# A change to a kernel

A Trainium2 kernel in Tile. Each change is traced through the code before it is run; then its result is given, and at the end why.

## The kernel

This version passes the check below.

~~~python
import math
from contextlib import ExitStack
import concourse.bass as bass
import concourse.tile as tile
from concourse import mybir
from concourse.bass import ts
from concourse.masks import make_identity
from concourse._compat import with_exitstack
F32 = mybir.dt.float32
AF = mybir.ActivationFunctionType
ALU = mybir.AluOpType
AX = mybir.AxisListType
EPS = 1e-5
NEG = 1e30
AHEAD = 14
@with_exitstack
def kernel_body(
    ctx: ExitStack,
    tc: tile.TileContext,
    x: bass.AP,
    mem: bass.AP,
    mask: bass.AP,
    factors: bass.AP,
    bias: bass.AP,
    out: bass.AP,
):
    nc = tc.nc
    P = 128
    B, S, D = x.shape
    M = mem.shape[1]
    R = factors.shape[0]
    NK = D // P
    NH = D // 512
    NT = B * S // P
    TPB = S // P
    RH = R // 2
    SCALE = 1.0 / math.sqrt(D)
    ISR = 1.0 / math.sqrt(R)
    xf = x.flatten_outer_dims()
    of = out.flatten_outer_dims()
    const = ctx.enter_context(tc.tile_pool(name="const", bufs=1))
    xpool = ctx.enter_context(tc.tile_pool(name="xpool", bufs=AHEAD + 6))
    fpool = ctx.enter_context(tc.tile_pool(name="fpool", bufs=3))
    work = ctx.enter_context(tc.tile_pool(name="work", bufs=2))
    small = ctx.enter_context(tc.tile_pool(name="small", bufs=4))
    ps_t = ctx.enter_context(tc.tile_pool(name="ps_t", bufs=2, space=bass.MemoryType.PSUM))
    ps_s = ctx.enter_context(tc.tile_pool(name="ps_s", bufs=2, space=bass.MemoryType.PSUM))
    ps_m = ctx.enter_context(tc.tile_pool(name="ps_m", bufs=4, space=bass.MemoryType.PSUM))
    ident = const.tile([P, P], F32, name="ident")
    make_identity(nc, ident)
    neghalf = const.tile([P, 1], F32, name="neghalf")
    nc.gpsimd.memset(neghalf, -0.5)
    mask_raw = const.tile([P, B, M], mask.dtype, name="mask_raw")
    nc.scalar.dma_start(
        mask_raw.rearrange("p b m -> p (b m)"),
        mask.rearrange("b m -> (b m)").partition_broadcast(P),
    )
    maskf = const.tile([P, B, M], F32, name="maskf")
    nc.vector.tensor_copy(maskf, mask_raw)
    valid = const.tile([P, B], F32, name="valid")
    nc.vector.tensor_reduce(valid, maskf, AX.X, ALU.max)
    nc.vector.tensor_scalar(maskf, maskf, NEG, -NEG, ALU.mult, ALU.add)
    bias_bc = const.tile([P, D], F32, name="bias_bc")
    nc.scalar.dma_start(bias_bc, bias.partition_broadcast(P))
    w = const.tile([P, NK, D], F32, name="w")
    fview = factors.rearrange("r (k p) e -> k p r e", p=P)
    def add_factors(step: int):
        k, half = divmod(step, 2)
        f = fpool.tile([P, RH, D], F32, tag="f", name=f"f_{step}")
        nc.sync.dma_start(f, fview[k, :, half * RH : (half + 1) * RH, :])
        if half == 0:
            nc.vector.tensor_add(w[:, k, :], f[:, 0, :], f[:, 1, :])
            for r in range(2, RH):
                nc.vector.tensor_add(w[:, k, :], w[:, k, :], f[:, r, :])
        else:
            for r in range(1, RH):
                nc.gpsimd.tensor_add(f[:, 0, :], f[:, 0, :], f[:, r, :])
            nc.vector.tensor_add(w[:, k, :], w[:, k, :], f[:, 0, :])
    def load_memory(b: int):
        m = work.tile([M, D], F32, tag="mem", name=f"mem_{b}")
        nc.scalar.dma_start(m, mem[b])
        pt = ps_t.tile([P, NK, M], F32, tag="tp", name=f"pmem_{b}")
        for k in range(NK):
            nc.tensor.transpose(pt[:, k, :], m[:, ts(k, P)], ident[:M, :M])
        mT = work.tile([P, NK, M], F32, tag="memT", name=f"memT_{b}")
        nc.scalar.copy(mT, pt)
        return m, mT
    def normed_transposed(src, name: str):
        stats = small.tile([P, NH, 6], F32, tag="stats", name=f"st_{name}")
        for n in range(NH):
            nc.vector.bn_stats(stats[:, n, :], src[:, ts(n, 512)])
        mv = small.tile([P, 2], F32, tag="mv", name=f"mv_{name}")
        nc.vector.bn_aggr(mv, stats)
        rstd = small.tile([P, 1], F32, tag="rstd", name=f"rs_{name}")
        nc.gpsimd.tensor_scalar_add(rstd, mv[:, 1:2], EPS)
        nc.gpsimd.tensor_tensor(rstd, rstd, neghalf, ALU.pow)
        h = work.tile([P, D], F32, tag="h", name=f"h_{name}")
        nc.vector.tensor_scalar(h, src, mv[:, 0:1], rstd, ALU.subtract, ALU.mult)
        hT = work.tile([P, NK, P], F32, tag="hT", name=f"hT_{name}", bufs=3)
        for g in range(NK // 4):
            pt = ps_t.tile([P, 4, P], F32, tag="tp", name=f"pt_{name}_{g}")
            for j in range(4):
                nc.tensor.transpose(pt[:, j, :], h[:, ts(4 * g + j, P)], ident)
            nc.scalar.copy(hT[:, 4 * g : 4 * g + 4, :], pt)
        return hT
    def attention(i: int, m, mT):
        b = i // TPB
        xt = xpool.tile([P, D], F32, tag="x", name=f"x_{i}")
        nc.sync.dma_start(xt, xf[ts(i, P), :])
        hT = normed_transposed(xt, f"a{i}")
        sc = ps_s.tile([P, M], F32, tag="s", name=f"sc_{i}")
        for k in range(NK):
            nc.tensor.matmul(sc, hT[:, k, :], mT[:, k, :], start=(k == 0), stop=(k == NK - 1))
        s = small.tile([P, M], F32, tag="sm", name=f"sm_{i}")
        nc.vector.scalar_tensor_tensor(s, sc, SCALE, maskf[:, b, :], ALU.mult, ALU.add)
        nmax = small.tile([P, 1], F32, tag="nmax", name=f"nmax_{i}")
        nc.vector.tensor_reduce(nmax, s, AX.X, ALU.max, negate=True)
        e = small.tile([P, M], F32, tag="e", name=f"e_{i}")
        den = small.tile([P, 1], F32, tag="den", name=f"den_{i}")
        nc.scalar.activation(e, s, AF.Exp, bias=nmax, accum_out=den)
        rden = small.tile([P, 1], F32, tag="rden", name=f"rden_{i}")
        nc.vector.reciprocal(rden, den)
        nc.vector.tensor_mul(rden, rden, valid[:, b : b + 1])
        pe = ps_s.tile([M, P], F32, tag="s", name=f"pe_{i}")
        nc.tensor.transpose(pe, e, ident)
        eT = small.tile([M, P], F32, tag="eT", name=f"eT_{i}")
        nc.scalar.copy(eT, pe)
        for n in range(NH):
            ro = ps_m.tile([P, 512], F32, tag="mm", name=f"ro_{i}_{n}")
            nc.tensor.matmul(ro, eT, m[:, ts(n, 512)], start=True, stop=True)
            nc.vector.scalar_tensor_tensor(
                xt[:, ts(n, 512)], ro, rden, xt[:, ts(n, 512)], ALU.mult, ALU.add
            )
        return xt
    def feed_forward(i: int, xt):
        hT = normed_transposed(xt, f"f{i}")
        nc.gpsimd.tensor_add(xt, xt, bias_bc)
        acc = [ps_m.tile([P, 512], F32, tag="mm", name=f"y_{i}_{n}") for n in range(NH)]
        for k in range(NK):
            for n in range(NH):
                nc.tensor.matmul(
                    acc[n], hT[:, k, :], w[:, k, ts(n, 512)], start=(k == 0), stop=(k == NK - 1)
                )
        for n in range(NH):
            nc.vector.scalar_tensor_tensor(
                xt[:, ts(n, 512)], acc[n], ISR, xt[:, ts(n, 512)], ALU.mult, ALU.add
            )
        nc.gpsimd.dma_start(of[ts(i, P), :], xt)
    NSTEP = 2 * NK
    done = 0
    held = {}
    m = mT = None
    for i in range(NT + AHEAD):
        if i < NT:
            if i % TPB == 0:
                m, mT = load_memory(i // TPB)
            held[i] = attention(i, m, mT)
        upto = NSTEP if i + 1 >= AHEAD else min(NSTEP, i + 1)
        while done < upto:
            add_factors(done)
            done += 1
        if i >= AHEAD:
            feed_forward(i - AHEAD, held.pop(i - AHEAD))
_INS = ["x", "ctx_2048", "mask_BxS2_bk0", "L0_ffn_factors", "L0_ffn_bias"]
_OUTS = [((8, 1024, 1024), "float32")]
def kernel(**inputs):
    import numpy as _np
    import concourse.bacc as _bacc
    import concourse.tile as _tile
    from concourse import mybir as _mybir
    from concourse.bass_utils import run_bass_kernel_spmd as _run
    nc = _bacc.Bacc("TRN2", target_bir_lowering=False, num_devices=1)
    arrays, args = {}, []
    for name in _INS:
        a = _np.ascontiguousarray(inputs[name])
        arrays[f"in_{name}_dram"] = a
        args.append(nc.dram_tensor(f"in_{name}_dram", a.shape, _mybir.dt.from_np(a.dtype), kind="ExternalInput").ap())
    for i, (shape, dtype) in enumerate(_OUTS):
        dt = _mybir.dt.from_np(_np.dtype(dtype))
        args.append(nc.dram_tensor(f"out_{i}_dram", shape, dt, kind="ExternalOutput").ap())
    with _tile.TileContext(nc) as tc:
        kernel_body(tc, *args)
    r = _run(nc, [arrays], core_ids=[0])
    got = tuple(r.results[0][f"out_{i}_dram"] for i in range(len(_OUTS)))
    return got[0]
~~~

## The check

Each version is built for the chip and then run in the instruction-level simulator with its race detector on. The run must end, and the outputs must be finite and agree with the reference within bounds. A version can fail by a data race, a semaphore race, a deadlock, NaN or inf, wrong values, a read of memory that it has not written, or a refusal by the build. The simulator fills memory that was never written with NaN and refuses most reads of bytes that still belong to an earlier tile. Tile gives a tile its slot at its first write; tiles of one tag take their slots in the order in which the code first writes them, while other ready work may be reordered; a deadlock over slots is found when the kernel is built. The race detector takes semaphore waits and drains, with what follows from them, as order. Queue order serves between TensorE's matmuls and transposes, except in the row-tile case below; on another engine it does not order a compute instruction's write after an earlier compute instruction's read, whatever the distance. It also counts as data races, when nothing orders them, two engines on one PSUM bank and 32-partition quadrant, reads included; two matmuls from different row tiles of one tiling mode into one bank and quadrant; and two Pool instructions in which different Q7 cores both read or both write the same 16 partitions, the cores being counted from each operand's start partition. A wait on an engine's compute instruction covers its earlier compute instructions. Most reads of SBUF or PSUM bytes last written under another tensor's name are refused, padding included.

## Change 1, to the kernel above

~~~diff
--- before.py
+++ after.py
@@ -12,7 +12,6 @@
 AX = mybir.AxisListType
 EPS = 1e-5
 NEG = 1e30
-AHEAD = 14
 @with_exitstack
 def kernel_body(
     ctx: ExitStack,
@@ -29,138 +28,461 @@
     B, S, D = x.shape
     M = mem.shape[1]
     R = factors.shape[0]
-    NK = D // P
-    NH = D // 512
-    NT = B * S // P
-    TPB = S // P
-    RH = R // 2
-    SCALE = 1.0 / math.sqrt(D)
+    Q = 32
+    NA = P // Q
+    DA = D // NA
+    NC = DA // Q
+    KH = NC // 2
+    H = D // 2
+    G = 4 * P
+    NG = B * S // G
+    GPB = S // G
     ISR = 1.0 / math.sqrt(R)
     xf = x.flatten_outer_dims()
     of = out.flatten_outer_dims()
+    ctx.enter_context(tc.manual_schedule())
     const = ctx.enter_context(tc.tile_pool(name="const", bufs=1))
-    xpool = ctx.enter_context(tc.tile_pool(name="xpool", bufs=AHEAD + 6))
-    fpool = ctx.enter_context(tc.tile_pool(name="fpool", bufs=3))
-    work = ctx.enter_context(tc.tile_pool(name="work", bufs=2))
-    small = ctx.enter_context(tc.tile_pool(name="small", bufs=4))
-    ps_t = ctx.enter_context(tc.tile_pool(name="ps_t", bufs=2, space=bass.MemoryType.PSUM))
-    ps_s = ctx.enter_context(tc.tile_pool(name="ps_s", bufs=2, space=bass.MemoryType.PSUM))
-    ps_m = ctx.enter_context(tc.tile_pool(name="ps_m", bufs=4, space=bass.MemoryType.PSUM))
+    xpool = ctx.enter_context(tc.tile_pool(name="xpool", bufs=12))
+    big = ctx.enter_context(tc.tile_pool(name="big", bufs=9))
+    work = ctx.enter_context(tc.tile_pool(name="work", bufs=1))
+    small = ctx.enter_context(tc.tile_pool(name="small", bufs=3))
+    psum = ctx.enter_context(tc.tile_pool(name="psum", bufs=8, space=bass.MemoryType.PSUM))
+    def bank(name: str):
+        return psum.tile([P, 512], F32, tag="ps", name=name)
+    def big_tile(shape, name: str):
+        return big.tile(shape, F32, tag="big", name=name)
     ident = const.tile([P, P], F32, name="ident")
     make_identity(nc, ident)
-    neghalf = const.tile([P, 1], F32, name="neghalf")
+    neghalf = const.tile([P, 4], F32, name="neghalf")
     nc.gpsimd.memset(neghalf, -0.5)
     mask_raw = const.tile([P, B, M], mask.dtype, name="mask_raw")
+    maskf = const.tile([P, B, M], F32, name="maskf")
+    valid = const.tile([P, B], F32, name="valid")
+    bias_bc = const.tile([P, D], F32, name="bias_bc")
+    st = {}
+    def load_memory(b: int, eng):
+        m = work.tile([P, D], F32, tag="mem", name=f"mem_{b}")
+        eng.dma_start(m[:M], mem[b])
+        eng.dma_start(m[M:], mem[b])
+        st["mem", b] = m
+    def centre_memory(b: int, eng):
+        m = st["mem", b]
+        mc = xpool.tile([P, D], F32, tag="x", name=f"memc_{b}")
+        msum = small.tile([P, 1], F32, tag="msum", name=f"msum_{b}")
+        nc.scalar.activation(mc[:M], m[:M], AF.Copy, accum_out=msum[:M])
+        mneg = small.tile([P, 1], F32, tag="mneg", name=f"mneg_{b}")
+        nc.gpsimd.tensor_scalar_mul(mneg[:M], msum[:M], -1.0 / D)
+        nc.scalar.activation(mc[:M], m[:M], AF.Identity, bias=mneg[:M])
+        mb = work.tile([P, M // Q, DA], F32, tag="memb", name=f"memb_{b}")
+        for a in range(NA):
+            for g in range(M // Q):
+                eng.dma_start(mb[ts(a, Q), g, :], mc[ts(g, Q), ts(a, DA)])
+        st["memb", b] = mb
+    def transpose_memory(b: int):
+        mT = work.tile([P, NC, M], F32, tag="memT", name=f"memT_{b}")
+        mb = st.pop(("memb", b)).rearrange("p g (c i) -> p g c i", i=Q)
+        nc.vector.transpose(mT.rearrange("p c (g j) -> p g c j", j=Q), mb)
+        st["memT", b] = mT
+    def load_blocks(g: int, eng):
+        for h in range(2):
+            xb = big_tile([P, 8, DA], f"xb_{g}_{h}")
+            t0 = g * G + h * 2 * P
+            for a in range(NA):
+                eng.dma_start(
+                    xb[ts(a, Q)],
+                    xf[t0 : t0 + 2 * P, ts(a, DA)].rearrange("(t j) d -> j t d", j=Q),
+                )
+            st["xb", g, h] = xb
+    def load_rows(g: int, eng):
+        for t in range(4):
+            xt = xpool.tile([P, D], F32, tag="x", name=f"x_{g}_{t}")
+            eng.dma_start(xt, xf[ts(4 * g + t, P), :])
+            st["x", g, t] = xt
+    def row_sums(g: int):
+        s1 = small.tile([P, 4], F32, tag="s1", name=f"sum_{g}")
+        junk = work.tile([P, D], F32, tag="junk", name=f"junk_{g}")
+        for t in range(4):
+            nc.scalar.activation(junk, st["x", g, t], AF.Copy, accum_out=s1[:, t : t + 1])
+        nmean = small.tile([P, 4], F32, tag="nmean", name=f"nmean_{g}")
+        nc.gpsimd.tensor_scalar_mul(nmean, s1, -1.0 / D)
+        st["nmean", g] = nmean
+    def row_squares(g: int):
+        nmean = st.pop(("nmean", g))
+        ss = small.tile([P, 4], F32, tag="ss", name=f"ss_{g}")
+        junk = work.tile([P, D], F32, tag="junk", name=f"junk2_{g}")
+        for t in range(4):
+            nc.scalar.activation(
+                junk, st["x", g, t], AF.Square, bias=nmean[:, t : t + 1], accum_out=ss[:, t : t + 1]
+            )
+        rs = small.tile([P, 4], F32, tag="rs", name=f"rs_{g}")
+        nc.gpsimd.tensor_scalar_add(rs, ss, D * EPS)
+        nc.gpsimd.tensor_tensor(rs, rs, neghalf, ALU.pow)
+        st["rs", g] = rs
+    def transpose_blocks(g: int, h: int):
+        xb = st["xb", g, h]
+        flat = xb.rearrange("p t d -> p (t d)")
+        nc.vector.transpose(flat, flat)
+    def scores(g: int):
+        mT = st["memT", g // GPB]
+        ps = bank(f"scT_{g}")
+        for c in range(NC):
+            for h in range(2):
+                nc.tensor.matmul(
+                    ps[ts(h, M), : 2 * P].rearrange("p (t j) -> p t j", j=Q),
+                    mT[:, c, :],
+                    st["xb", g, h][:, :, ts(c, Q)],
+                    start=(c == 0),
+                    stop=(c == NC - 1),
+                )
+        scT = work.tile([P, 2 * P], F32, tag="scT", name=f"scTs_{g}")
+        nc.scalar.copy(scT, ps[:, : 2 * P])
+        st.pop(("xb", g, 0)), st.pop(("xb", g, 1))
+        st["scT", g] = scT
+    def scores_back(g: int):
+        scT = st.pop(("scT", g))
+        ps = bank(f"sc_{g}")
+        for q in range(2):
+            nc.tensor.transpose(ps[:, ts(q, P)], scT[:, ts(q, P)], ident)
+        st["sc", g] = ps
+    def softmax(g: int):
+        b = g // GPB
+        sc = st.pop(("sc", g))[:, : 2 * P].rearrange("p (q h m) -> p q h m", q=2, h=2)
+        rs = st.pop(("rs", g)).rearrange("p (h q) -> p q h", h=2)
+        s = work.tile([P, 2, 2, M], F32, tag="sm", name=f"sm_{g}")
+        nc.vector.tensor_tensor(
+            s, sc, rs.unsqueeze(3).broadcast_to([P, 2, 2, M]), ALU.mult
+        )
+        s4 = s.rearrange("p q h m -> p (q h) m")
+        nc.vector.tensor_tensor(
+            s4, s4, maskf[:, b, :].unsqueeze(1).broadcast_to([P, 4, M]), ALU.add
+        )
+        nmax = small.tile([P, 4], F32, tag="nmax", name=f"nmax_{g}")
+        nc.vector.tensor_reduce(nmax, s4, AX.X, ALU.max, negate=True)
+        e = work.tile([P, 4, M], F32, tag="e", name=f"e_{g}")
+        den = small.tile([P, 4], F32, tag="den", name=f"den_{g}")
+        for k in range(4):
+            nc.scalar.activation(
+                e[:, k], s4[:, k], AF.Exp, bias=nmax[:, k : k + 1], accum_out=den[:, k : k + 1]
+            )
+        st["e", g], st["den", g] = e, den
+    def weights_back(g: int):
+        b = g // GPB
+        e = st.pop(("e", g)).rearrange("p k m -> p (k m)")
+        rden = small.tile([P, 4], F32, tag="rden", name=f"rden_{g}")
+        nc.vector.reciprocal(rden, st.pop(("den", g)))
+        st["rden", g] = rden
+        ps = bank(f"eTp_{g}")
+        for q in range(2):
+            nc.tensor.transpose(ps[:, ts(q, P)], e[:, ts(q, P)], ident)
+        eT = work.tile([P, 2, P], F32, tag="eT", name=f"eT_{g}")
+        nc.scalar.mul(eT.rearrange("p q t -> p (q t)"), ps[:, : 2 * P], valid[:, b : b + 1])
+        st["eT", g] = eT
+    def read_out(g: int, q: int):
+        m = st["mem", g // GPB]
+        eT = st["eT", g]
+        for n in range(2):
+            for h in range(2):
+                ps = bank(f"ro_{g}_{q}_{n}_{h}")
+                nc.tensor.matmul(
+                    ps, eT[ts(h, M), q, :], m[ts(h, M), ts(n, H)], start=True, stop=True
+                )
+                st["ro", g, q, n, h] = ps
+    def residual(g: int, q: int):
+        rden = st["rden", g]
+        for n in range(2):
+            for h in range(2):
+                xt = st["x", g, 2 * h + q][:, ts(n, H)]
+                k = 2 * q + h
+                nc.vector.scalar_tensor_tensor(
+                    xt, st.pop(("ro", g, q, n, h)), rden[:, k : k + 1], xt, ALU.mult, ALU.add
+                )
+    def norm_stats(g: int, q: int):
+        mv = small.tile([P, 2, 2], F32, tag="mv", name=f"mv_{g}_{q}")
+        for h in range(2):
+            xt = st["x", g, 2 * h + q]
+            stats = small.tile([P, 2, 6], F32, tag="stats", name=f"st_{g}_{q}_{h}")
+            for n in range(2):
+                nc.vector.bn_stats(stats[:, n, :], xt[:, ts(n, H)])
+            nc.vector.bn_aggr(mv[:, h, :], stats)
+        rstd = small.tile([P, 2], F32, tag="rstd", name=f"rstd_{g}_{q}")
+        nc.gpsimd.tensor_scalar_add(rstd, mv[:, :, 1], EPS)
+        nc.gpsimd.tensor_tensor(rstd, rstd, neghalf[:, :2], ALU.pow)
+        nb = small.tile([P, 2], F32, tag="nb", name=f"nb_{g}_{q}")
+        nc.gpsimd.tensor_tensor(nb, mv[:, :, 0], rstd, ALU.mult)
+        nc.gpsimd.tensor_scalar_mul(nb, nb, -1.0)
+        st["norm", g, q] = rstd, nb
+    def normalize(g: int, q: int):
+        rstd, nb = st.pop(("norm", g, q))
+        h2 = big_tile([P, 2, D], f"h_{g}_{q}")
+        for h in range(2):
+            nc.scalar.activation(
+                h2[:, h, :],
+                st["x", g, 2 * h + q],
+                AF.Identity,
+                bias=nb[:, h : h + 1],
+                scale=rstd[:, h : h + 1],
+            )
+        st["h", g, q] = h2
+    def add_bias(g: int, q: int):
+        for h in range(2):
+            xt = st["x", g, 2 * h + q]
+            nc.gpsimd.tensor_add(xt, xt, bias_bc)
+    def relayout(g: int, q: int, eng):
+        h2 = st.pop(("h", g, q))
+        hb = big_tile([P, 2, 4, DA], f"hb_{g}_{q}")
+        for t in range(4):
+            for a in range(NA):
+                eng.dma_start(hb[ts(a, Q), :, t, :], h2[ts(t, Q), :, ts(a, DA)])
+        st["hb", g, q] = hb
+    def transpose_rows(g: int, q: int):
+        hb = st.pop(("hb", g, q))
+        hT = big_tile([P, 2, NC, P], f"hT_{g}_{q}")
+        for h in range(2):
+            nc.vector.transpose(
+                hT[:, h].rearrange("p c (t j) -> p t c j", j=Q),
+                hb[:, h].rearrange("p t (c i) -> p t c i", i=Q),
+            )
+        st["hT", g, q] = hT
+    def combine_rows(g: int, q: int, which=(1, 2, 4, 3)):
+        hT = st["hT", g, q]
+        a11, a12 = hT[:, 0, :KH], hT[:, 0, KH:]
+        a21, a22 = hT[:, 1, :KH], hT[:, 1, KH:]
+        if which[0] == 1:
+            s1, s2, s4 = (
+                work.tile([P, KH, P], F32, tag=f"s_{k}", name=f"s{k}_{g}_{q}") for k in (1, 2, 4)
+            )
+            st["ops", g, q] = {
+                1: (a11, "b11"),
+                5: (s1, "t1"),
+                6: (s2, "t2"),
+                3: (s4, "b22"),
+                7: (a21, "t3"),
+                2: (a12, "b21"),
+                4: (a22, "t4"),
+            }
+            st["s", g, q] = s1, s2, s4
+        s1, s2, s4 = st["s", g, q]
+        for k in which:
+            if k == 1:
+                nc.vector.tensor_add(s1, a21, a22)
+            if k == 2:
+                nc.vector.tensor_sub(s2, s1, a11)
+            if k == 4:
+                nc.vector.tensor_sub(s4, a12, s2)
+            if k == 3:
+                nc.vector.tensor_sub(a21, a11, a21)
+    wq = {}
+    UNITS = [(1, "u", True), (5, "v", True), (6, "u", False), (3, "v", False),
+             (7, "u", False), (2, "z", True), (4, "u", False)]
+    GIVES = {1: (0, 0), 5: (1, 1), 6: (0, 1), 3: (0, 1), 7: (1, 1), 2: (0, 0), 4: (1, 0)}
+    def product(g: int, q: int, u: int):
+        p, key, first = UNITS[u]
+        lhs, rhs = st["ops", g, q][p]
+        if first:
+            st["y", g, q, key] = bank(f"y{key}_{g}_{q}")
+        ps = st["y", g, q, key]
+        for c in range(KH):
+            nc.tensor.matmul(
+                ps,
+                lhs[:, c, :],
+                wq[rhs][:, c, :],
+                start=(first and c == 0),
+                stop=(c == KH - 1),
+                skip_group_check=True,
+            )
+    def give(g: int, q: int, u: int):
+        p, key, _ = UNITS[u]
+        h, n = GIVES[p]
+        xt = st["x", g, 2 * h + q][:, ts(n, H)]
+        nc.vector.scalar_tensor_tensor(xt, st["y", g, q, key], ISR, xt, ALU.mult, ALU.add)
+    def store(g: int, q: int, eng):
+        for h in range(2):
+            t = 2 * h + q
+            eng.dma_start(of[ts(4 * g + t, P), :], st.pop(("x", g, t)))
+    for key in ("b11", "t2", "b22", "b21", "t1", "t3", "t4"):
+        wq[key] = const.tile([P, KH, H], F32, name=key)
+    QUADS = [("b11", "t2"), ("b21", "b22")]
+    NS = NC // 2
+    def load_factor(step: int, r: int):
+        f = big_tile([P, 2, D], f"f_{step}_{r}")
+        for a in (0, 2, 1, 3):
+            eng = nc.sync if a < 2 else nc.scalar
+            d0 = a * DA + 2 * step * Q
+            eng.dma_start(
+                f[ts(a, Q)], factors[r, d0 : d0 + 2 * Q, :].rearrange("(c i) e -> i c e", i=Q)
+            )
+        return f
+    def sum_on_pe(f, first: bool, last: bool, banks):
+        for c in range(2):
+            for n in range(2):
+                nc.tensor.matmul(banks[c, n], ident, f[:, c, ts(n, H)], start=first, stop=last)
+    def combine_factors(step: int):
+        c = slice(2 * (step % 2), 2 * (step % 2) + 2)
+        w = {key: tile[:, c, :] for key, tile in wq.items()}
+        if step < 2:
+            nc.vector.tensor_sub(w["t1"], w["t2"], w["b11"])
+        else:
+            nc.vector.tensor_sub(w["t3"], w["b22"], wq["t2"][:, c, :])
+            nc.vector.tensor_sub(w["t2"], w["b22"], w["t1"])
+            nc.vector.tensor_sub(w["t4"], w["b21"], w["t2"])
     nc.scalar.dma_start(
         mask_raw.rearrange("p b m -> p (b m)"),
         mask.rearrange("b m -> (b m)").partition_broadcast(P),
     )
-    maskf = const.tile([P, B, M], F32, name="maskf")
+    load_memory(0, nc.scalar)
+    load_blocks(0, nc.sync)
+    load_rows(0, nc.scalar)
+    nc.scalar.dma_start(bias_bc, bias.partition_broadcast(P))
     nc.vector.tensor_copy(maskf, mask_raw)
-    valid = const.tile([P, B], F32, name="valid")
     nc.vector.tensor_reduce(valid, maskf, AX.X, ALU.max)
     nc.vector.tensor_scalar(maskf, maskf, NEG, -NEG, ALU.mult, ALU.add)
-    bias_bc = const.tile([P, D], F32, name="bias_bc")
-    nc.scalar.dma_start(bias_bc, bias.partition_broadcast(P))
-    w = const.tile([P, NK, D], F32, name="w")
-    fview = factors.rearrange("r (k p) e -> k p r e", p=P)
-    def add_factors(step: int):
-        k, half = divmod(step, 2)
-        f = fpool.tile([P, RH, D], F32, tag="f", name=f"f_{step}")
-        nc.sync.dma_start(f, fview[k, :, half * RH : (half + 1) * RH, :])
-        if half == 0:
-            nc.vector.tensor_add(w[:, k, :], f[:, 0, :], f[:, 1, :])
-            for r in range(2, RH):
-                nc.vector.tensor_add(w[:, k, :], w[:, k, :], f[:, r, :])
-        else:
-            for r in range(1, RH):
-                nc.gpsimd.tensor_add(f[:, 0, :], f[:, 0, :], f[:, r, :])
-            nc.vector.tensor_add(w[:, k, :], w[:, k, :], f[:, 0, :])
-    def load_memory(b: int):
-        m = work.tile([M, D], F32, tag="mem", name=f"mem_{b}")
-        nc.scalar.dma_start(m, mem[b])
-        pt = ps_t.tile([P, NK, M], F32, tag="tp", name=f"pmem_{b}")
-        for k in range(NK):
-            nc.tensor.transpose(pt[:, k, :], m[:, ts(k, P)], ident[:M, :M])
-        mT = work.tile([P, NK, M], F32, tag="memT", name=f"memT_{b}")
-        nc.scalar.copy(mT, pt)
-        return m, mT
-    def normed_transposed(src, name: str):
-        stats = small.tile([P, NH, 6], F32, tag="stats", name=f"st_{name}")
-        for n in range(NH):
-            nc.vector.bn_stats(stats[:, n, :], src[:, ts(n, 512)])
-        mv = small.tile([P, 2], F32, tag="mv", name=f"mv_{name}")
-        nc.vector.bn_aggr(mv, stats)
-        rstd = small.tile([P, 1], F32, tag="rstd", name=f"rs_{name}")
-        nc.gpsimd.tensor_scalar_add(rstd, mv[:, 1:2], EPS)
-        nc.gpsimd.tensor_tensor(rstd, rstd, neghalf, ALU.pow)
-        h = work.tile([P, D], F32, tag="h", name=f"h_{name}")
-        nc.vector.tensor_scalar(h, src, mv[:, 0:1], rstd, ALU.subtract, ALU.mult)
-        hT = work.tile([P, NK, P], F32, tag="hT", name=f"hT_{name}", bufs=3)
-        for g in range(NK // 4):
-            pt = ps_t.tile([P, 4, P], F32, tag="tp", name=f"pt_{name}_{g}")
-            for j in range(4):
-                nc.tensor.transpose(pt[:, j, :], h[:, ts(4 * g + j, P)], ident)
-            nc.scalar.copy(hT[:, 4 * g : 4 * g + 4, :], pt)
-        return hT
-    def attention(i: int, m, mT):
-        b = i // TPB
-        xt = xpool.tile([P, D], F32, tag="x", name=f"x_{i}")
-        nc.sync.dma_start(xt, xf[ts(i, P), :])
-        hT = normed_transposed(xt, f"a{i}")
-        sc = ps_s.tile([P, M], F32, tag="s", name=f"sc_{i}")
-        for k in range(NK):
-            nc.tensor.matmul(sc, hT[:, k, :], mT[:, k, :], start=(k == 0), stop=(k == NK - 1))
-        s = small.tile([P, M], F32, tag="sm", name=f"sm_{i}")
-        nc.vector.scalar_tensor_tensor(s, sc, SCALE, maskf[:, b, :], ALU.mult, ALU.add)
-        nmax = small.tile([P, 1], F32, tag="nmax", name=f"nmax_{i}")
-        nc.vector.tensor_reduce(nmax, s, AX.X, ALU.max, negate=True)
-        e = small.tile([P, M], F32, tag="e", name=f"e_{i}")
-        den = small.tile([P, 1], F32, tag="den", name=f"den_{i}")
-        nc.scalar.activation(e, s, AF.Exp, bias=nmax, accum_out=den)
-        rden = small.tile([P, 1], F32, tag="rden", name=f"rden_{i}")
-        nc.vector.reciprocal(rden, den)
-        nc.vector.tensor_mul(rden, rden, valid[:, b : b + 1])
-        pe = ps_s.tile([M, P], F32, tag="s", name=f"pe_{i}")
-        nc.tensor.transpose(pe, e, ident)
-        eT = small.tile([M, P], F32, tag="eT", name=f"eT_{i}")
-        nc.scalar.copy(eT, pe)
-        for n in range(NH):
-            ro = ps_m.tile([P, 512], F32, tag="mm", name=f"ro_{i}_{n}")
-            nc.tensor.matmul(ro, eT, m[:, ts(n, 512)], start=True, stop=True)
-            nc.vector.scalar_tensor_tensor(
-                xt[:, ts(n, 512)], ro, rden, xt[:, ts(n, 512)], ALU.mult, ALU.add
-            )
-        return xt
-    def feed_forward(i: int, xt):
-        hT = normed_transposed(xt, f"f{i}")
-        nc.gpsimd.tensor_add(xt, xt, bias_bc)
-        acc = [ps_m.tile([P, 512], F32, tag="mm", name=f"y_{i}_{n}") for n in range(NH)]
-        for k in range(NK):
-            for n in range(NH):
-                nc.tensor.matmul(
-                    acc[n], hT[:, k, :], w[:, k, ts(n, 512)], start=(k == 0), stop=(k == NK - 1)
-                )
-        for n in range(NH):
-            nc.vector.scalar_tensor_tensor(
-                xt[:, ts(n, 512)], acc[n], ISR, xt[:, ts(n, 512)], ALU.mult, ALU.add
-            )
-        nc.gpsimd.dma_start(of[ts(i, P), :], xt)
-    NSTEP = 2 * NK
-    done = 0
-    held = {}
-    m = mT = None
-    for i in range(NT + AHEAD):
-        if i < NT:
-            if i % TPB == 0:
-                m, mT = load_memory(i // TPB)
-            held[i] = attention(i, m, mT)
-        upto = NSTEP if i + 1 >= AHEAD else min(NSTEP, i + 1)
-        while done < upto:
-            add_factors(done)
-            done += 1
-        if i >= AHEAD:
-            feed_forward(i - AHEAD, held.pop(i - AHEAD))
+    done = set()
+    def unit(g: int, q: int, u: int):
+        product(g, q, u)
+        give(g, q, u)
+        done.add((g, q, u))
+    def beside(i: int, s: int):
+        if (i, s) == (0, 0):
+            centre_memory(0, nc.scalar)
+            row_sums(0)
+            transpose_blocks(0, 0)
+            transpose_blocks(0, 1)
+        if (i, s) == (0, 1):
+            transpose_memory(0)
+            row_squares(0)
+        if (i, s) == (0, 2):
+            scores(0)
+        if (i, s) == (0, 3):
+            scores_back(0)
+            softmax(0)
+        if (i, s) == (1, 0):
+            weights_back(0)
+            read_out(0, 0)
+            residual(0, 0)
+        if (i, s) == (1, 1):
+            norm_stats(0, 0)
+            read_out(0, 1)
+            normalize(0, 0)
+            relayout(0, 0, nc.sync)
+            residual(0, 1)
+        if (i, s) == (1, 2):
+            norm_stats(0, 1)
+            normalize(0, 1)
+            add_bias(0, 0)
+            relayout(0, 1, nc.scalar)
+        if (i, s) == (1, 3):
+            transpose_rows(0, 0)
+            add_bias(0, 1)
+        if (i, s) == (2, 0):
+            combine_rows(0, 0)
+            unit(0, 0, 0)
+            transpose_rows(0, 1)
+        if (i, s) == (2, 1):
+            unit(0, 0, 1)
+        if (i, s) == (2, 2):
+            combine_rows(0, 1)
+            unit(0, 1, 0)
+            load_blocks(1, nc.sync)
+        if (i, s) == (2, 3):
+            unit(0, 1, 1)
+            load_rows(1, nc.scalar)
+        if (i, s) == (3, 1):
+            transpose_blocks(1, 0)
+            row_sums(1)
+        if (i, s) == (3, 2):
+            transpose_blocks(1, 1)
+            row_squares(1)
+    for step in range(NS):
+        left, right = (wq[key][:, 2 * (step % 2) : 2 * (step % 2) + 2, :] for key in QUADS[step // 2])
+        sums = {(c, n): bank(f"sum_{step}_{c}_{n}") for c in range(2) for n in range(2)}
+        first = None
+        for s in range(4):
+            f = load_factor(step, s)
+            fp = load_factor(step, 4 + s)
+            sum_on_pe(fp, s == 0, s == 3, sums)
+            if s == 0:
+                first = f
+            else:
+                for n, w in enumerate((left, right)):
+                    nc.vector.tensor_add(w, (first if s == 1 else f)[:, :, ts(n, H)], f[:, :, ts(n, H)] if s == 1 else w)
+            beside(step, s)
+        for n, w in enumerate((left, right)):
+            for c in range(2):
+                nc.vector.tensor_add(w[:, c, :], sums[c, n], w[:, c, :])
+        combine_factors(step)
+    for g in range(NG):
+        n, m = g + 1, g + 2
+        more, most = n < NG, m < NG
+        bn = n // GPB
+        if g > 0:
+            store(g - 1, 1, nc.sync)
+        if most:
+            load_blocks(m, nc.sync)
+            load_rows(m, nc.sync)
+        for k in range(14):
+            q, u = divmod(k, 7)
+            if (g, q, u) not in done:
+                product(g, q, u)
+            if k == 0:
+                if g > 0:
+                    combine_rows(g, 0, (4, 3))
+                if more:
+                    scores(n)
+            if k == 1:
+                if g > 0:
+                    transpose_rows(g, 1)
+                if more:
+                    scores_back(n)
+            if k == 2 and more:
+                softmax(n)
+            if k == 3:
+                if more:
+                    weights_back(n)
+                if g > 0:
+                    combine_rows(g, 1, (1, 2))
+            if k == 4:
+                if more:
+                    read_out(n, 0)
+                if most:
+                    row_sums(m)
+                if g > 0:
+                    combine_rows(g, 1, (4, 3))
+                    add_bias(g, 1)
+            if k == 5 and more:
+                residual(n, 0)
+            if k == 6 and more:
+                norm_stats(n, 0)
+                read_out(n, 1)
+            if k == 7:
+                store(g, 0, nc.sync)
+                if more:
+                    normalize(n, 0)
+                    relayout(n, 0, nc.sync)
+                    residual(n, 1)
+                if m % GPB == 0 and most:
+                    load_memory(m // GPB, nc.sync)
+            if k == 8 and more:
+                norm_stats(n, 1)
+                add_bias(n, 0)
+                normalize(n, 1)
+                relayout(n, 1, nc.sync)
+            if k == 9 and most:
+                transpose_blocks(m, 0)
+                row_squares(m)
+                if m % GPB == 0:
+                    centre_memory(m // GPB, nc.sync)
+            if k == 10 and most:
+                transpose_blocks(m, 1)
+            if k == 12 and more:
+                transpose_rows(n, 0)
+            if k == 13:
+                if more:
+                    combine_rows(n, 0, (1, 2))
+                if most and m % GPB == 0:
+                    transpose_memory(m // GPB)
+            if (g, q, u) not in done:
+                give(g, q, u)
+    store(NG - 1, 1, nc.sync)
 _INS = ["x", "ctx_2048", "mask_BxS2_bk0", "L0_ffn_factors", "L0_ffn_bias"]
 _OUTS = [((8, 1024, 1024), "float32")]
 def kernel(**inputs):
~~~

### Trace

1. The diff, hunk by hunk.
   - Constants: AHEAD goes; Q=32, NA=4, DA=256, NC=8, KH=4, H=512, G=512, NG=16, GPB=2 come in (B=8, S=D=1024, M=64).
   - `tc.manual_schedule()` is entered, so issue follows code order.
   - Pools: `xpool` 12 slots, `big` 9, `work` 1, `small` 3, and one PSUM tag `ps` with 8 banks.
   - Attention: 32x32 Vector transposes of x and centred memory, scores on two column halves, softmax over four row tiles.
   - Feed-forward: seven products per tile pair (`UNITS`, `GIVES`), operands in `hT` and in tags `s_1`, `s_2`, `s_4`, weights in `wq`.
   - Factor sums: half on TensorE through `ident`, half on VectorE, over four steps; `beside` interleaves group 0 and part of group 1.
   - Main loop: 14 slots k per group.

2. Space, in bytes per partition.
   - const: ident 512, neghalf 32 padded, maskf 2048, valid 32, bias 4096, wq 7 x 8192 = 57344. That is 64064, plus mask_raw at 512 to 2048.
   - xpool 12 x 4096 = 49152; big 9 x 8192 = 73728.
   - work: mem 4096, memb 2048, memT 2048, junk 4096, scT, sm, e, eT 1024 each, s tags 3 x 2048. Sum 22528.
   - small: 13 tags x 3 slots, 12 at 32 and stats at 64, 1344.
   - Total 211328 with a one-byte mask and 212864 with a four-byte one. The SBUF page of the Trainium skill leaves about 208 KiB after the descriptor scratch. The smaller total fits, by about 1,500 bytes; the larger is at the limit, too close to call; the mask's dtype is not printed.

3. Scores layout. After the in-place transpose, `xb` holds at partition a*32+i, column (t, c*32+j), the value x[t*32+j, a*256+c*32+i]. `mT` holds the matching D index at partition a*32+i, chunk c. Contraction indices agree. Centring memory replaces centring x, and `rs` = (ss + D*EPS)^-0.5 already carries 1/sqrt(D). The two h outputs lie on partitions 0-63 and 64-127, so each `start` clears its own quadrants.

4. Softmax indices. Row tile is 2h+q; `rs` is viewed "(h q) -> q h", `den` uses k=2q+h, and `residual` uses the same k. The read-out uses row halves h=0 and h=1, but each (n, h) has its own bank, so two row tiles do not meet in one bank.

5. Product algebra. t1=B12-B11, t2=B22-t1, t3=B22-B12, and t4=B21-t2 with its sign reversed. Bank u gathers P1, P6, P7, P4 and is added out after each; bank v gathers P5, P3; z is P2. This gives C11=P1+P2, C12=(P1+P6)+(P5+P3), C22=P5+(P1+P6+P7), C21=P1+P6+P7+P4 with the reversed t4. These are right. `wq["t2"]` holds B12 until steps 2 and 3 overwrite it, after t1 and t3 have read it.

6. Do the PSUM banks exceed eight? In steps 2 and 3, four sums plus yu and yv for q=0 and q=1 make 8. In the main loop at g=0, k=5: yv of q=0 ended at k=3, so yu_0_0, yu_0_1, yv_0_1, four read-out banks and z make 8. At k=4 of g=0 the eTp bank is already copied out. The count closes at exactly 8.

7. Do the `s_*` tags hold? They come from `work`, bufs=1, with `tag=f"s_{k}"`: no q in the tag, so one slot each.
   - Steady state, g>0: `combine_rows(g, 1, (1, 2))` runs at k=3, after the q=0 products at k=1 (s1) and k=2 (s2). `(4, 3)` runs at k=4, after k=3 read s4. At k=13 the next group's s1 and s2 follow the q=1 reads at k=8 and k=9; its s4 at the next k=0 follows k=10. That order is consistent.
   - Group 0 differs. `beside(2, 0)` calls `combine_rows(0, 0)` with the default (1, 2, 4, 3), writing s1_0_0, s2_0_0 and s4_0_0. Only `unit(0, 0, 0)` (a11) and `unit(0, 0, 1)` (s1) run before (2, 2).
   - `beside(2, 2)` calls `combine_rows(0, 1)`, again with all four. Its `tensor_add(s1, ...)` can take the s_1 slot, since product 5 has read it.
   - Then `nc.vector.tensor_sub(s2, s1, a11)` is the first write of s2_0_1. The only s_2 slot belongs to s2_0_0, whose remaining reader is `product(0, 0, 2)`.

8. When is that reader issued? (0, 0, 2) is not in `done`, so it comes from the main loop at g=0, k=2, after factor steps 2 and 3 end. Its rhs is `wq["t2"]`, finally written by `combine_factors` in steps 2 and 3 on VectorE, behind the blocked `tensor_sub` in the same queue. `tc.manual_schedule()` keeps VectorE's instructions in code order, so they cannot pass the blocked write. TensorE then also lacks its operand.

9. Could another line free s2_0_0 early? Python keeps it in `st["ops", 0, 0]` and `st["s", 0, 0]`, but the tile's release follows its accessors, and the later matmul is one of them. No second slot exists under bufs=1. The same cycle holds for s_4: s4_0_0 is still wanted by `product(0, 0, 3)` at k=3. The cycle does not depend on timing.

10. Other pools up to that point. `big` at step 2 holds hT_0_0, hT_0_1, two xb tiles and a few factor tiles, within 9. `xpool` holds at most four rows and one memc. No earlier shortage appears.

11. Weighing. The arithmetic, banks and space close, the space only narrowly. The slot cycle on `s_2` (then `s_4`) is certain on every schedule that keeps the code's order, and a cycle over slots is met when the kernel is built, before any value or race could be examined. The forecast is a deadlock at the first write of s2_0_1.

Verdict before the run: it deadlocks (chance of passing: 5 in 100).

### Result

The version deadlocked.

~~~text
DeadlockException: Deadlock detected!
Tile s2_0_1_511 (needed by I-514, InstTensorTensor from kernel.py::269) is waiting for a slot of tag 's_2' of pool 'work' (bufs=1); all of that tag's slots are held by s2_0_0_457.
Tile sum_3_0_0_570 (needed by I-584, InstMatmult from kernel.py::318) is waiting for a slot of tag 'ps' of pool 'psum' (bufs=8); all of that tag's slots are held by sum_2_0_0_438, sum_2_0_1_439, sum_2_1_0_440, sum_2_1_1_441, yu_0_0_463, yu_0_1_517, yv_0_0_488, yv_0_1_549.
Tile f_3_2_613 (needed by I-614, InstDMACopy from kernel.py::311) is waiting for a slot of tag 'big' of pool 'big' (bufs=9); all of that tag's slots are held by f_2_3_533, f_3_0_574, f_3_1_588, f_3_4_579, f_3_5_593, hT_0_0_428, hT_0_1_469, xb_1_0_523, xb_1_1_528.
If the tiles on a line above must be live at the same time, raise bufs= for their tag or give some of them another tag.
  line 503, in kernel: with _tile.TileContext(nc) as tc:
~~~

## Trying a fix

Step 7 found this: I-514 writes s2_0_1_511 while s2_0_0_457 holds the one s_2 slot; the sum_3_0_0_570 and f_3_2_613 lines follow. With no room for more buffers, group 0 must postpone s2, s4 and the a21 update, like later groups.

~~~diff
--- before.py
+++ after.py
@@ -381,5 +381,5 @@
             unit(0, 0, 1)
         if (i, s) == (2, 2):
-            combine_rows(0, 1)
+            combine_rows(0, 1, (1,))
             unit(0, 1, 0)
             load_blocks(1, nc.sync)
@@ -439,6 +439,5 @@
                 if more:
                     weights_back(n)
-                if g > 0:
-                    combine_rows(g, 1, (1, 2))
+                combine_rows(g, 1, (1, 2) if g > 0 else (2,))
             if k == 4:
                 if more:
@@ -446,6 +445,6 @@
                 if most:
                     row_sums(m)
+                combine_rows(g, 1, (4, 3))
                 if g > 0:
-                    combine_rows(g, 1, (4, 3))
                     add_bias(g, 1)
             if k == 5 and more:
~~~

Only s1 is now written before the main loop; s2 follows product(0, 0, 2) at k=2, and s4 follows product(0, 0, 3) at k=3. Both precede their q=1 readers at k=9 and k=10. Space is unchanged, and PSUM still peaks at eight banks. The bias is still added once. Hidden risks are the narrow SBUF total, an untested slot order in the main loop, or wrong values from the new layouts. Chance of passing: 77 in 100.

The patched version stopped with an error in the simulator.

~~~text
RuntimeError: this transposing instruction writes a block's results over that block's input or a later one's, which is refused. Write the output to bytes that the input does not cover.
~~~

### A second try, on top of the first

The deadlock over s_2 is gone, and another fault that it hid now shows. The message names no instruction; it refuses a transpose that writes over its own input. The change's `nc.vector.transpose(flat, flat)` in `transpose_blocks` does exactly that: `flat` views one xb tile as 128 by 2048, and every 32x32 block lands on the bytes it was read from. `transpose_memory` and `transpose_rows` read one tile and write another, and the TensorE transposes write PSUM, so this is the only such place. A repair has to supply separate output bytes and hand them to `scores`. The big pool fits: at k=9 it holds one hT, two hb and two xb tiles, so the output is a sixth of nine.

~~~diff
--- before.py
+++ after.py
@@ -121,6 +121,9 @@
     def transpose_blocks(g: int, h: int):
         xb = st["xb", g, h]
-        flat = xb.rearrange("p t d -> p (t d)")
-        nc.vector.transpose(flat, flat)
+        xT = big_tile([P, 8, DA], f"xT_{g}_{h}")
+        nc.vector.transpose(
+            xT.rearrange("p t d -> p (t d)"), xb.rearrange("p t d -> p (t d)")
+        )
+        st["xb", g, h] = xT
     def scores(g: int):
         mT = st["memT", g // GPB]
~~~

Input and output are now two live tiles of one tag, so they cannot overlap, and `scores` reads the same shape from `st`. Each call adds one big tile: four live at step 0, five at step 3, six at k=9, all within nine, with no extra space. The remaining risk is a race or wrong values in the rest of the rewritten kernel, which the simulator has not yet run through to the end. Chance of passing: 80 in 100.

The patched version passed the check.

The run confirms that both faults are gone, with values, races and space accepted; it was not on a chip. The patch cures them, giving up the early s2, s4 and a21 work of group 0, q=1, beside the factor steps, and the in-place transpose. "Only s1 is now written before the main loop" holds only for q=1: `combine_rows(0, 0)` still writes s1, s2 and s4 there. The first try's "must postpone" is too strict for the a21 update, which writes no `s_*` tile and reads none; only the writes of s2 and s4 had to move. The first try ran without the second try's edit, but the second was not run without the first.

## Why change 1 failed

The deciding rule comes from how Tile gives out slots: when all of its tag's slots are held, a tile waits at its first write until an earlier tile of its tag is released, after that tile's last accessor. Where `tc.manual_schedule()` keeps the code's order and no other slot of the tag can come free, as with bufs=1, an accessor that stands behind the waiting write in the same engine's queue, or that needs a result from behind it, can then never run. The kernel before the change had no `s_*` tags, and each `feed_forward` issued all its matmuls in the call that made their `hT`, with no later group's work between.

The second rule comes from the simulator's refusal: on an SBUF tile, as here, a transposing instruction may not write a block's results over that block's input or a later one's. In `transpose_blocks` output and input were the same `flat` view. The kernel before the change transposed on TensorE, from SBUF into separate PSUM tiles, so its transposes could not overlap their inputs. The deadlock stopped the build first, which is why this fault showed only after the first try.

On a chip. The build stops while the instructions are being ordered, so no program exists and nothing reaches a chip.

The trace in hindsight. Steps 7 and 8 decided the first failure: the `s_2` slot, and its reader placed after both remaining factor steps. Recounted, step 6 holds: four sums and four y banks make 8.

The `s_4` cycle of step 9 is not reported, since the `s_2` write blocks first; the patched version writes `s4_0_1` at k=4, after the k=3 read, so it lacks that cycle too.

Step 3 had the index mapping right and called the transpose in-place, but did not ask whether a transpose may write over its own input. With the deadlock mended, that alone stopped the run.

Step 2 left the mask dtype open. The patched version has the same pools and slot counts and passed, so the SBUF total fits. Its run also bears out the layouts and the product algebra of steps 3 to 5.

To carry over. When a software-pipelined kernel under `tc.manual_schedule()` gets a prologue that issues only some of a tile's readers early, check each tag there separately against its slot count: no remaining reader of the tile that holds the needed slot may stand behind the next tile's first write in the same queue, or need a result from behind it. The steady loop's ordering does not guarantee this. A deadlock at build can hide faults of single instructions, so check also each transposing instruction whose output overlaps its input.
